# A change to a kernel

A Trainium2 kernel in raw Bass. Each change is traced through the code before it is run; then its result is given, and at the end why.

## The inputs

From the reference program:

~~~python
kernel_name = 'mk_gnn_preln_d4_gnn_r32_c6fd5d'
~~~

The reference program's inputs, by name, type and shape:

~~~text
x: float32 [3125, 64]
src: int32 [103125]
dst: int32 [103125]
edge_attr_64: float32 [103125, 64]
edge_attr_64_n2: float32 [103125, 64]
edge_type_8: int32 [103125]
edge_weight: float32 [103125]
L0_gnn_W_self: float32 [2, 64, 64]
L0_gnn_W_neigh: float32 [2, 64, 64]
L0_gnn_b_neigh: float32 [2, 64]
L1_gnn_a_mu0: float32 [64]
L1_gnn_a_ls0: float32 [64]
L1_gnn_a_mu1: float32 [64]
L1_gnn_a_ls1: float32 [64]
L1_gnn_W0: float32 [64, 64]
L1_gnn_b0: float32 [64]
L1_gnn_W1: float32 [64, 64]
L1_gnn_b1: float32 [64]
L2_gnn_W1l: float32 [64, 320]
L2_gnn_b1l: float32 [320]
L2_gnn_W1r: float32 [64, 320]
L2_gnn_b1r: float32 [320]
L2_gnn_att1: float32 [5, 64]
L2_gnn_bias1: float32 [64]
L2_gnn_W2l: float32 [64, 320]
L2_gnn_b2l: float32 [320]
L2_gnn_W2r: float32 [64, 320]
L2_gnn_b2r: float32 [320]
L2_gnn_att2: float32 [5, 64]
L2_gnn_bias2: float32 [64]
L2_gnn_Wfc: float32 [64, 64]
L2_gnn_bfc: float32 [64]
L3_gnn_W1: float32 [8, 64, 64]
L3_gnn_Q1: float32 [8, 64, 4]
L3_gnn_K1: float32 [8, 64, 4]
L3_gnn_b1: float32 [64]
L3_gnn_W2: float32 [8, 64, 64]
L3_gnn_Q2: float32 [8, 64, 4]
L3_gnn_K2: float32 [8, 64, 4]
L3_gnn_b2: float32 [64]
~~~

## The kernel

This version passes the check below. Parts that the changes do not touch are left out, as marked.

~~~python
import concourse.bass as bass
from concourse import mybir
# ... lines 3 to 8 stand in the diff
P = 128
N = 3125
E = 103125
D = 64
BN = 125
NB = N // BN
C = 128
NCH = 832
NT = 7
NS = NT * P
EP = 125
HALF = 8
U = 2 * HALF
# ... lines 22 to 25 left out
R = 8
HA = 5
HR = 4
# ... lines 29 to 31 left out
SLOPE = 0.2
FAR = -1e30
SRC, SRC_TYPE, BLOCK, DLOC, WEIGHT, SRC_LO, SRC_HI, TYPE = range(8)
assert NCH * C >= E + NB * C and NCH % U == 0 and NS >= NCH
def build(nc, io, out):
    ctx = ExitStack()
    with ctx:
        phase = [0]
        def sb(name, shape, dt=F32, stack=ctx):
            return stack.enter_context(nc.sbuf_tensor(f"{name}_{phase[0]}", shape, dt))
        def pb(name, shape, dt=F32, stack=ctx):
            return stack.enter_context(nc.psum_tensor(f"{name}_{phase[0]}", shape, dt))
        def sem(name):
            return ctx.enter_context(nc.semaphore(name))
# ... lines 46 to 48 left out
        slots = nc.dram_tensor("slots", [NG, P, R * HALF], I32, kind="Internal").ap()
        node_table = nc.dram_tensor("node_table", [N, D], F32, kind="Internal").ap()
        xl_table = nc.dram_tensor("xl_table", [N, HA * D + HA], F32, kind="Internal").ap()
        rel_table = nc.dram_tensor("rel_table", [N * R, D + HR], F32, kind="Internal").ap()
        stash_a = nc.dram_tensor("stash_a", [NG, P, HALF * (HA * D + HA)], F32, kind="Internal").ap()
        stash_r = nc.dram_tensor("stash_r", [NG, P, HALF * (D + HR)], F32, kind="Internal").ap()
# ... lines 55 to 60 stand in the diff
        key = sb("key", [P, NT, C])
        rows = sb("rows", [1, 2, NS], I32)
        bc_n = sb("bc_n", [BN, 9, D])
        bc_big = sb("bc_big", [BN, 4, HA * D])
        att_bc = sb("att_bc", [P, 2, HA * D])
# ... lines 66 to 68 left out
        w2 = sb("w2", [D, 4, HA * D])
# ... lines 70 to 76 left out
        dve_step = sem("dve_step")
        steps = [0]
        def link(ins):
            steps[0] += 1
            ins.then_inc(dve_step, 1)
            nc.vector.wait_ge(dve_step, steps[0])
# ... lines 83 to 101 left out
        with st:
# ... lines 103 to 120 left out
            be = sb("be", [P, 2, NT], F32, st)
# ... lines 122 to 127 left out
            off = sb("off", [P, NT], I32, st)
# ... lines 129 to 144 left out
            with nc.Block() as block:
# ... lines 146 to 212 left out
                def _(pe):
# ... lines 214 to 217 left out
                    for k in range(2):
                        last = nc.tensor.transpose(ps_row[0:NT, k * P:(k + 1) * P], be[:, k, :], ident[:, :])
                    last.then_inc(s_rowsT, 1)
                    pe.wait_ge(s_slotA, 1)
                    for a in range(NREC):
                        if a >= 2:
                            pe.wait_ge(s_slotC, a - 1)
                        for t in range(NT):
                            last = nc.tensor.transpose(ps_turn[:, a % 2, t * P:(t + 1) * P], fin[:, a, t, :], ident[:, :])
                        last.then_inc(s_slotT, 1)
                @block.scalar
                def _(act):
                    act.wait_ge(s_rowsT, 1)
                    nc.scalar.activation(rows7[:, :, :], ps_row[0:NT, 0:2 * P].rearrange("t (k c) -> t k c", k=2),
                                         ACT.Copy).then_inc(s_rowsC, 1)
                    for a in range(NREC):
                        act.wait_ge(s_slotT, a + 1)
                        dest = rec[:, :, a, :] if a in (SRC, SRC_TYPE, BLOCK) else rec[:, :, a, :].bitcast(F32)
                        nc.scalar.activation(dest, ps_turn[:, a % 2, 0:NS].rearrange("p (g e) -> p g e", e=HALF), ACT.Copy).then_inc(s_slotC, 1)
                    act.wait_ge(s_x, 16 * 39)
                    for k in (1, 3):
                        last = nc.scalar.activation(e_ls[:, k, :], e_ls[:, k, :], ACT.Exp)
                    last.then_inc(s_slotC, 1)
                @block.vector
                def _(dve):
# ... lines 243 to 248 stand in the diff
                    link(v.tensor_copy(dst_f[:, :], dst_l[:, :]))
                    for b in range(1, NB):
                        link(v.tensor_scalar(cmp_l[:, :], dst_f[:, :], float(BN * b), None, ALU.is_lt, ALU.add,
                                             accum_out=cnt[:, b:b + 1]))
                    v.tensor_copy(t_f[:, 0:1], part[:, 0:1]).then_inc(s_cnt, 1)
                    dve.wait_ge(s_sum, 1)
                    link(v.tensor_copy(first[:, :], ps_cnt[:, 0:NB + 1]))
                    link(v.tensor_tensor(nb[:, :], first[:, 1:NB + 1], first[:, 0:NB], ALU.subtract))
# ... lines 257 to 349 left out
                    def _(act):
                        norm(act, None, "scalar", tiles)
                    @block.vector
                    def _(dve):
                        norm(None, dve, "vector", tiles)
# ... lines 355 to 358 left out
            def at(self, n):
                return self.base + self.credit + n
# ... lines 361 to 371 left out
        turned_copied = Counted("turned_copied")
# ... lines 373 to 383 left out
        def stage_half(sp, stage, i, h, others=()):
# ... lines 385 to 391 left out
        def gather_loop(pool, stage, G, width, table, field):
            with pool.Fori(0, TURNS) as i:
                for h in range(2):
                    pool.wait_ge(staged[h].sem, staged[h].at(16 * i + 16))
                    pool.sem_inc(pool_seen, 1)
# ... lines 397 to 404 left out
        def zero_sums(ps, zero, banks):
            for k in range(banks):
                nc.tensor.matmul(ps[:, k * BANK:(k + 1) * BANK], zero[:, 0:P], zero[:, :], start=True, stop=True)
        def sum_chunk(ps_sum, S, j, M, width, block):
            return nc.tensor.matmul(ps_sum[0:BN, bass.ds(block * P, width)], S[:, j, :], M,
# ... lines 410 to 412 left out
        def once(name):
            return sem(f"{name}_{phase[0]}")
        dense_ready = Counted("dense_ready")
        turned_b = Counted("blocks_turned")
# ... lines 417 to 423 stand in the diff
                catT = sb("catT", [P, 2, P], F32, es)
                ps_t = pb("ps_t", [P, 2, BANK], F32, es)
                ps_o = pb("ps_o", [P, 2, 2, BANK], F32, es)
                with nc.Block() as block:
                    @block.vector
                    def _(dve):
                        if before is not None:
                            before(dve)
                        dve.sem_inc(dense_ready.sem, 1)
# ... lines 433 to 438 stand in the diff
                    @block.tensor
                    def _(pe):
                        pe.wait_ge(dense_ready.sem, dense_ready.at(1))
                        def turn(b):
                            if b >= 2:
                                pe.wait_ge(copied_b.sem, copied_b.at(b - 1))
                            nc.tensor.transpose(ps_t[0:k, b % 2, 0:BN], cat[:, b, :], ident[0:BN, 0:BN]).then_inc(turned_b.sem, 1)
                        turn(0)
                        for b in range(NB):
# ... lines 448 to 450 left out
                            if b >= 2:
                                pe.wait_ge(taken_b.sem, taken_b.at(b - 1))
                            for n, w in enumerate(pieces):
                                last = nc.tensor.matmul(ps_o[0:BN, b % 2, n, 0:w.shape[1]], catT[0:k, b % 2, 0:BN], w,
                                                        start=True, stop=True)
                            last.then_inc(multiplied_b.sem, 1)
                    @block.scalar
                    def _(act):
                        for b in range(NB):
                            act.wait_ge(turned_b.sem, turned_b.at(b + 1))
                            if b >= 2:
                                act.wait_ge(multiplied_b.sem, multiplied_b.at(b - 1))
                            nc.scalar.activation(catT[0:k, b % 2, 0:BN], ps_t[0:k, b % 2, 0:BN], ACT.Copy).then_inc(copied_b.sem, 1)
                    if sp_program is not None:
# ... lines 465 to 470 stand in the diff
        def bcn(ap):
            return ap.unsqueeze(1).to_broadcast([BN, NB, D])
        def bcd(ap):
            return ap.unsqueeze(2).to_broadcast([BN, NB, D])
        def write_table(tile):
            phase[0] += 1
            written = once("table_written")
            with nc.Block() as block:
                @block.sync
                def _(sp):
                    sp.dma_start(node_table.rearrange("(b p) f -> p b f", p=BN), tile).then_inc(written, 16)
                    sp.wait_ge(written, 16)
        def weighted_sums(SUM, hist):
            phase[0] += 1
            es = ExitStack()
            with es:
# ... lines 487 to 490 left out
                S = sb("onehots", [P, U, BN], F32, es)
# ... lines 492 to 497 left out
                ready, finished, hist_made, hist_stored, hist_loaded = (once(x) for x in (
# ... lines 499 to 514 left out
                    def _(pool):
                        gather_loop(pool, stage, G, D, node_table, SRC)
                    @block.scalar
                    def _(act):
                        with act.Fori(0, TURNS) as i:
                            for h in range(2):
                                act.wait_ge(staged[h].sem, staged[h].at(16 * i + 16))
                                for j in range(HALF * h, HALF * (h + 1)):
                                    act.wait_ge(gathered[j].sem, gathered[j].at(16 * i + 16))
                                    nc.scalar.activation(M[:, j, 0:D], G[:, j, :], ACT.Copy,
                                                         scale=stage_f[:, h, WEIGHT, j % HALF:j % HALF + 1]).then_inc(msg_made.sem, 1)
# ... lines 526 to 573 left out
        def attribute_sums(SUM, attr):
            phase[0] += 1
            es = ExitStack()
            with es:
# ... lines 578 to 581 left out
                S = sb("onehots", [P, U, BN], F32, es)
                zero = sb("zero_bank", [P, BANK], F32, es)
                ps_sum = pb("ps_sum", [P, 7 * BANK], F32, es)
                ready, finished = (once(x) for x in ("set_up", "loop_over"))
# ... lines 586 to 599 left out
                    def _(pool):
                        gather_loop(pool, stage, G, D, node_table, SRC)
# ... lines 602 to 643 left out
            CAT = sb("cat", [BN, NB, 2 * D], F32, ls)
# ... lines 645 to 649 left out
                def before(dve, l=l):
                    v = nc.vector
                    if l == 0:
                        link(v.tensor_scalar(has[:, :], deg_in[:, :], 0.0, None, ALU.is_gt))
                        link(v.tensor_scalar(inv_deg[:, :], deg_in[:, :], 1.0, None, ALU.max))
                        link(v.reciprocal(inv_deg[:, :], inv_deg[:, :]))
                        link(v.tensor_tensor(inv_deg[:, :], inv_deg[:, :], has[:, :], ALU.mult))
                    link(v.tensor_copy(CAT[:, :, 0:D], H[:, :, :]))
                    link(v.tensor_tensor(CAT[:, :, D:2 * D], SUM[:, :, 0:D], bcd(inv_deg[:, :]), ALU.mult))
                def take(dve, b, ps):
                    return nc.vector.tensor_copy(H[:, b, :], ps[:, 0, 0:D])
                def after(dve, l=l):
                    v = nc.vector
                    link(v.tensor_tensor(H[:, :, :], H[:, :, :], bcn(bc_n[:, l, :]), ALU.add))
                    if l == 0:
                        link(v.tensor_scalar(H[:, :, :], H[:, :, :], 0.0, None, ALU.max))
                    else:
                        link(v.tensor_tensor(X[:, :, :], X[:, :, :], H[:, :, :], ALU.add))
# ... lines 668 to 681 left out
                def _(dve):
                    v = nc.vector
                    link(v.tensor_scalar(norm_of[:, 0, :], deg_out[:, :], 1.0, None, ALU.max))
                    v.tensor_scalar(norm_of[:, 1, :], deg_in[:, :], 1.0, None, ALU.max).then_inc(roots, 1)
                    dve.wait_ge(roots, 2)
                    link(v.reciprocal(norm_of[:, :, :], norm_of[:, :, :]))
                    for k, deg in enumerate((deg_out, deg_in)):
                        link(v.tensor_scalar(has[:, :], deg[:, :], 0.0, None, ALU.is_gt))
                        link(v.tensor_tensor(norm_of[:, k, :], norm_of[:, k, :], has[:, :], ALU.mult))
                    link(v.tensor_tensor(H[:, :, :], H[:, :, :], bcd(norm_of[:, 0, :]), ALU.mult))
                @block.scalar
                def _(act):
                    act.wait_ge(roots, 1)
                    nc.scalar.activation(norm_of[:, :, :], norm_of[:, :, :], ACT.Sqrt).then_inc(roots, 1)
# ... lines 696 to 699 left out
                def before(dve, l=l):
                    v = nc.vector
                    link(v.tensor_tensor(AGG[:, :, :], SUM[:, :, 0:D], bcn(e_ls[:, 2 * l, :]), ALU.mult))
                    link(v.tensor_tensor(H[:, :, :], SUM[:, :, D:2 * D], bcn(e_ls[:, 2 * l + 1, :]), ALU.mult))
                    link(v.tensor_tensor(AGG[:, :, :], AGG[:, :, :], H[:, :, :], ALU.add))
                    link(v.tensor_tensor(AGG[:, :, :], AGG[:, :, :], bcd(norm_of[:, 1, :]), ALU.mult))
                def take(dve, b, ps):
                    return nc.vector.tensor_copy(H[:, b, :], ps[:, 0, 0:D])
                def after(dve, l=l):
                    v = nc.vector
                    link(v.tensor_tensor(H[:, :, :], H[:, :, :], bcn(bc_n[:, 2 + l, :]), ALU.add))
                    if l == 0:
                        link(v.tensor_scalar(H[:, :, :], H[:, :, :], 0.0, None, ALU.max))
                        link(v.tensor_tensor(H[:, :, :], H[:, :, :], bcd(norm_of[:, 0, :]), ALU.mult))
                    else:
                        link(v.tensor_reduce(red[:, :], H[:, :, :], AX, ALU.max))
                        link(v.tensor_tensor(H[:, :, :], H[:, :, :], bcd(red[:, :]), ALU.subtract))
# ... lines 717 to 719 left out
                def _(act):
                    nc.scalar.activation(H[:, :, :], H[:, :, :], ACT.Exp).then_inc(exps, 1)
                @block.vector
                def _(dve):
                    v = nc.vector
                    dve.wait_ge(exps, 1)
                    link(v.tensor_reduce(red[:, :], H[:, :, :], AX, ALU.add))
                    link(v.reciprocal(red[:, :], red[:, :]))
                    link(v.tensor_tensor(H[:, :, :], H[:, :, :], bcd(red[:, :]), ALU.mult))
                    link(v.tensor_tensor(X[:, :, :], X[:, :, :], H[:, :, :], ALU.add))
        masks_dram = nc.dram_tensor("masks", [P, 4 * NS], F32, kind="Internal").ap()
        row_masks_dram = nc.dram_tensor("row_masks", [HA, 6 * NS], F32, kind="Internal").ap()
        PEN_L, PEN_R, CONT, LAST = range(4)
        ROW_L, ROW_R, ROW_C, LINK_L, LINK_R, LINK_C = range(6)
        def segments_phase():
            phase[0] += 1
            es = ExitStack()
            with es:
# ... lines 738 to 748 left out
                with nc.Block() as block:
# ... lines 750 to 781 left out
                    def _(pe):
# ... lines 783 to 794 left out
                        for t in range(NT):
                            last = nc.tensor.transpose(ps_c[:, t * HA:(t + 1) * HA], link_n[:, t * P:(t + 1) * P], ident[0:HA, 0:HA])
                        last.then_inc(links_turned, 1)
                    @block.sync
                    def _(sp):
                        sp.wait_ge(masks_made, 1)
                        sp.dma_start(masks_dram, masks[:, :, :, :].rearrange("p m t c -> p (m t c)")).then_inc(masks_stored, 16)
                        sp.dma_start(row_masks_dram, row_m[:, :, :].rearrange("p m c -> p (m c)")).then_inc(masks_stored, 16)
                        sp.wait_ge(masks_stored, 32)
# ... lines 804 to 815 left out
        def softmax_phase(SCORE, heads, leaky, with_self):
            phase[0] += 1
            es = ExitStack()
            with es:
# ... lines 820 to 834 left out
                with nc.Block() as block:
                    @block.sync
                    def _(sp):
                        sp.dma_start(masks[:, :, :].rearrange("p m c -> p (m c)"), masks_dram).then_inc(sm_masks_in.sem, 16)
                        sp.dma_start(row_m[:, :, :].rearrange("p m c -> p (m c)"), row_masks_dram).then_inc(sm_masks_in.sem, 16)
                        sp.wait_ge(sm_masks_in.sem, sm_masks_in.at(32))
                    @block.tensor
                    def _(pe):
                        for n in range(len(fields)):
                            if n >= 2:
                                pe.wait_ge(sm_copied_in.sem, sm_copied_in.at(n - 1))
                            for t in range(NT):
                                last = nc.tensor.transpose(ps_t[:, n % 2, t * P:(t + 1) * P], SCORE[:, t * P:(t + 1) * P, n], ident[:, :])
                            last.then_inc(sm_turned_in.sem, 1)
                        for n, (tile, at) in enumerate(rounds):
                            pe.wait_ge(sm_ends_made.sem, sm_ends_made.at(n + 1))
                            for t in range(NT):
                                last = nc.tensor.transpose(ps_r[0:heads, t * P:(t + 1) * P], by_chunk(tile)[:, :, t, at], ident[:, :])
                            last.then_inc(sm_ends_turned.sem, 1)
                            pe.wait_ge(sm_carry_made.sem, sm_carry_made.at(n + 1))
                            for t in range(NT):
                                last = nc.tensor.transpose(ps_c[:, t * heads:(t + 1) * heads], carry[:, t * P:(t + 1) * P],
# ... lines 857 to 859 left out
                        for n, (tile, h) in enumerate(fields):
                            if n >= 2:
                                pe.wait_ge(sm_copied_out.sem, sm_copied_out.at(n - 1))
                            for t in range(NT):
                                last = nc.tensor.transpose(ps_t[:, n % 2, t * P:(t + 1) * P], tile[:, h, t * P:(t + 1) * P], ident[:, :])
                            last.then_inc(sm_turned_out.sem, 1)
                    @block.scalar
                    def _(act):
                        for n, (tile, h) in enumerate(fields):
                            act.wait_ge(sm_turned_in.sem, sm_turned_in.at(n + 1))
                            nc.scalar.activation(tile[:, h, :], ps_t[:, n % 2, 0:NS], ACT.Copy).then_inc(sm_copied_in.sem, 1)
                        for n, tile in enumerate((A, AS) if with_self else (A,)):
                            act.wait_ge(sm_exp_asked.sem, sm_exp_asked.at(n + 1))
                            nc.scalar.activation(tile[:, :, :], tile[:, :, :], ACT.Exp).then_inc(sm_exp_made.sem, 1)
                        for n in range(len(fields)):
                            act.wait_ge(sm_turned_out.sem, sm_turned_out.at(n + 1))
                            nc.scalar.activation(SCORE[:, :, n], ps_t[:, n % 2, 0:NS], ACT.Copy).then_inc(sm_copied_out.sem, 1)
                    @block.vector
                    def _(dve):
# ... lines 879 to 881 left out
                        def from_left(out_t, in_t, mask, op0, op1, start):
                            for h in range(heads):
                                last = v.tensor_tensor_scan(out_t[:, h, :], masks[:, mask, :], in_t[:, h, :], start, op0, op1)
                            link(last)
                        def from_right(out_t, in_t):
                            for h in range(heads):
                                last = v.tensor_tensor_scan(out_t[:, h, back], masks[:, PEN_R, back], in_t[:, h, back], FAR, ALU.add, ALU.max)
# ... lines 889 to 942 left out
                        dve.sem_inc(sm_out_made.sem, 1)
# ... lines 944 to 952 left out
        reduced = Counted("scores_reduced", 4)
        scored = Counted("scores_kept", 4)
# ... lines 955 to 965 stand in the diff
            act.dma_start(stash[bass.ds(2 * i + h, 1), :, :].rearrange("o p r -> (o p) r"),
                          G[:, HALF * h:HALF * (h + 1), 0:width].rearrange("p c f -> p (c f)")).then_inc(stashed[h].sem, 16)
        def pair_scores(SCORE, XR, l):
            phase[0] += 1
            FA = HA * D
            GW = FA + HA
            PW = FA + 2 * HA
            es = ExitStack()
            with es:
# ... lines 975 to 985 stand in the diff
                    def _(sp):
                        def stage_next(i, h):
                            sp.dma_start(stage[:, h, :, :].rearrange("p a e -> p (a e)"),
                                         slots[bass.ds(2 * i + h, 1), :, :].rearrange("o p r -> (o p) r")).then_inc(staged[h].sem, 16)
                        stage_next(0, 0)
                        stage_next(0, 1)
                        with sp.Fori(0, TURNS) as i:
                            for h in range(2):
                                for j in range(HALF * h, HALF * (h + 1)):
                                    sp.wait_ge(gathered[j].sem, gathered[j].at(16 * i + 16))
                                    sp.sem_inc(sp_seen, 1)
                                sp.dma_start(stash_a[bass.ds(2 * i + h, 1), :, :].rearrange("o p r -> (o p) r"),
                                             G[:, HALF * h:HALF * (h + 1), :].rearrange("p c f -> p (c f)")).then_inc(stashed[h].sem, 16)
                                sp.wait_ge(chunk_done.sem, chunk_done.at(i * U + HALF * (h + 1)))
                                sp.sem_inc(sp_seen, 1)
# ... lines 1001 to 1005 left out
                    def _(pool):
                        with pool.Fori(0, TURNS) as i:
                            for h in range(2):
# ... lines 1009 to 1011 left out
                                pool.sem_inc(pool_seen, 1)
# ... lines 1013 to 1017 left out
                    def _(pe):
# ... lines 1019 to 1024 left out
                        def turn(i, last_turn):
                            for h in range(2):
                                pe.wait_ge(staged[h].sem, staged[h].at(16 * i + 16))
                                pe.sem_inc(pe_seen, 1)
                                for q in range(HALF):
# ... lines 1030 to 1032 left out
                                    if q % 2 == 0:
                                        pair = 8 * i + j // 2
                                        pe.wait_ge(z_made.sem, z_made.at(pair - 1))
# ... lines 1036 to 1043 stand in the diff
                                        turn_next(i + h, 1 - h, q // 6)
                        turn_next(0, 0, 0)
                        turn_next(0, 0, 1)
# ... lines 1047 to 1050 left out
                    def _(act):
                        def keep_self(i, p):
# ... lines 1053 to 1056 left out
                            nc.scalar.activation(RED[:, 2 * p:2 * p + 2, 1:3, :], ps_Z[:, p % 2, :, FA:PW].rearrange("p c (k h) -> p c k h", h=HA),
                                                 ACT.Copy).then_inc(self_kept.sem, 1)
                        def turn(i, last_turn):
                            for p in range(8):
# ... lines 1061 to 1063 left out
                                nc.scalar.activation(Z[:, p % 4, :, :], Z[:, p % 4, :, :], ACT.Relu, scale=1.0 - SLOPE).then_inc(leaky_made.sem, 1)
# ... lines 1065 to 1073 left out
                    def _(dve):
                        v = nc.vector
                        def onehots(i, h):
# ... lines 1077 to 1133 left out
                for c, n in ((onehot_made, 2 * TURNS), (chunk_done, NCH), (turned, 4 * TURNS), (turned_copied, 4 * TURNS), (dest_made, NCH // 2),
# ... lines 1135 to 1137 left out
        def relation_scores(SCORE, XQ):
            phase[0] += 1
            FR = D + HR
            es = ExitStack()
            with es:
# ... lines 1143 to 1154 stand in the diff
                    def _(sp):
                        with sp.Fori(0, TURNS) as i:
                            for h in range(2):
                                stage_half(sp, stage, i, h, (stashed[h],))
                        for c in stashed:
                            sp.wait_ge(c.sem, c.at(16 * TURNS))
                    @block.gpsimd
                    def _(pool):
                        gather_loop(pool, stage, G, FR, rel_table, SRC_TYPE)
                    @block.tensor
                    def _(pe):
                        for c, n in ((chunk_done, U), (reduced, 4), (stashed[0], 16), (stashed[1], 16)):
                            nc.tensor.nop().then_inc(c.sem, n)
                        with pe.Fori(0, TURNS) as i:
                            for h in range(2):
                                pe.wait_ge(staged[h].sem, staged[h].at(16 * i + 16))
                                pe.sem_inc(pe_seen, 1)
                                pe.wait_ge(onehot_made.sem, onehot_made.at(2 * i + h + 1))
                                turn_onehots(pe, S, ps_T, h)
                                for q in range(HALF):
                                    j = HALF * h + q
                                    if q % 4 == 0:
# ... lines 1177 to 1184 stand in the diff
                        with act.Fori(0, TURNS) as i:
                            for h in range(2):
                                copy_turned(act, ST, ps_T, i, h, 0)
                                copy_turned(act, ST, ps_T, i, h, 1)
                                stash_half(act, G, FR, stash_r, i, h)
                    @block.vector
                    def _(dve):
                        v = nc.vector
                        link(v.memset(SCORE[:, NCH:NS, :], 0.0))
                        with dve.Fori(0, TURNS) as i:
                            for h in range(2):
                                dve.wait_ge(staged[h].sem, staged[h].at(16 * i + 16))
                                make_onehots(dve, stage_f, S, h).then_inc(onehot_made.sem, 1)
                                v.tensor_tensor(T1[:, h, :, :], pos[:, 0:R].unsqueeze(1).to_broadcast([P, HALF, R]),
                                                stage_f[:, h, TYPE, :].unsqueeze(2).to_broadcast([P, HALF, R]), ALU.is_equal).then_inc(leaky_made.sem, 1)
                                dve.wait_ge(leaky_made.sem, leaky_made.at(2 * i + h + 1))
                                dve.wait_ge(dest_made.sem, dest_made.at(2 * i + h + 1))
                                v.tensor_tensor(PQ[:, h, :, :, :], ps_Q[:, h, 0:HALF * R * HR].rearrange("p (c r h) -> p c r h", r=R, h=HR),
                                                T1[:, h, :, :].unsqueeze(3).to_broadcast([P, HALF, R, HR]), ALU.mult).then_inc(mult_made.sem, 1)
                                dve.wait_ge(mult_made.sem, mult_made.at(2 * i + h + 1))
                                v.tensor_reduce(RED[:, h, :, :], PQ[:, h, :, :, :].rearrange("p c r h -> p c h r"), AX, ALU.add).then_inc(reduced.sem, 1)
# ... lines 1206 to 1215 left out
        def shared_sums(SUM, SCORE, heads, width, stash, with_self):
# ... lines 1217 to 1219 left out
            with es:
# ... lines 1221 to 1223 left out
                S = sb("onehots", [P, U, BN], F32, es)
# ... lines 1225 to 1228 left out
                ready, finished = (once(x) for x in ("set_up", "loop_over"))
                with nc.Block() as block:
                    @block.sync
                    def _(sp):
                        with sp.Fori(0, TURNS) as i:
                            for h in range(2):
                                stage_half(sp, stage, i, h)
                                sp.dma_start(G[:, HALF * h:HALF * (h + 1), :].rearrange("p c f -> p (c f)"),
                                             stash[bass.ds(2 * i + h, 1), :, :].rearrange("o p r -> (o p) r")).then_inc(loaded[h].sem, 16)
# ... lines 1238 to 1261 left out
                    def _(pe):
# ... lines 1263 to 1265 left out
                        with pe.Fori(0, TURNS) as i:
                            for h in range(2):
                                pe.wait_ge(staged[h].sem, staged[h].at(16 * i + 16))
                                pe.sem_inc(pe_seen, 1)
                                for q in range(HALF):
# ... lines 1271 to 1276 left out
                                    sum_chunk(ps_sum, S, j, M[:, j, :], out_w, at[q % 4]).then_inc(chunk_done.sem, 1)
# ... lines 1278 to 1287 left out
        for l in range(2):
            FA = HA * D
            GW = FA + HA
            PW = FA + 2 * HA
            ls = ExitStack()
            with ls:
                phase[0] += 1
# ... lines 1295 to 1330 stand in the diff
                shared_sums(SUM, SCORE, HA, GW, stash_a, True)
                phase[0] += 1
                xt = ExitStack()
                with xt:
                    XL = sb("xl_again", [BN, NB, GW], F32, xt)
                    lone = sb("lone", [BN, NB], F32, xt)
                    own = sb("own", [BN, NB, D], F32, xt)
                    xl_back = once("xl_back")
                    with nc.Block() as block:
                        @block.sync
                        def _(sp):
                            sp.dma_start(XL[:, :, :], xl_table.rearrange("(b p) f -> p b f", p=BN)).then_inc(xl_back, 16)
# ... lines 1343 to 1356 left out
        with AGG_s:
            def take(dve, b, ps):
                v = nc.vector
                return v.tensor_tensor(H[:, b, :], ps[:, 0, 0:D], bc_n[:, 6, :], ALU.add)
            def after(dve):
                link(nc.vector.tensor_tensor(X[:, :, :], X[:, :, :], H[:, :, :], ALU.add))
            dense(H[:, :, :], D, [wfc[:, :]], take, None, after)
        norm_phase()
        for l in range(2):
            FR = D + HR
            ls = ExitStack()
            with ls:
                phase[0] += 1
# ... lines 1370 to 1389 stand in the diff
                                         T3[:, :, :, :].rearrange("p b r w -> p b (r w)")).then_inc(rel_stored, 16)
                            sp.wait_ge(rel_stored, 16)
                        dense(H[:, :, :], D, [w3[:, l, :, :].rearrange("p r f -> p (r f)"), wkq[:, l, :, :, :].rearrange("p k r h -> p (k r h)")],
                              take, None, after, store)
                    relation_scores(SCORE, XQ)
                softmax_phase(SCORE, HR, True, False)
                SUM = sb("sums", [BN, NB, D], F32, ls)
                shared_sums(SUM, SCORE, HR, FR, stash_r, False)
                with nc.Block() as block:
                    @block.vector
                    def _(dve):
                        v = nc.vector
                        link(v.tensor_tensor(H[:, :, :], SUM[:, :, :], bcn(bc_n[:, 7 + l, :]), ALU.add))
                        if l == 0:
                            link(v.tensor_scalar(H[:, :, :], H[:, :, :], 0.0, None, ALU.max))
                        else:
                            link(v.tensor_tensor(X[:, :, :], X[:, :, :], H[:, :, :], ALU.add))
# ... lines 1407 to 1409 left out
            def _(sp):
                sp.dma_start(out.rearrange("(b p) f -> p b f", p=BN), X[:, :, :]).then_inc(s_out, 16)
                sp.wait_ge(s_out, 16)
# ... lines 1413 to 1436 left out
~~~

## The check

Each version is built for the chip and then run in the instruction-level simulator with its race detector on. The run must end, and the outputs must be finite and agree with the reference within bounds. A version can fail by a data race, a semaphore race, a deadlock, NaN or inf, wrong values, a read of memory that it has not written, or a refusal by the build. The simulator fills memory that was never written with NaN and refuses most reads of bytes that still belong to an earlier tile.

## Change 1, to the kernel above

~~~diff
--- before.py
+++ after.py
@@ -3,6 +3,7 @@
 from concourse.alu_op_type import AluOpType as ALU
 from contextlib import ExitStack
 F32 = mybir.dt.float32
+BF16 = mybir.dt.bfloat16
 I32 = mybir.dt.int32
 ACT = mybir.ActivationFunctionType
 AX = mybir.AxisListType.X
@@ -55,6 +56,7 @@
         X = sb("X", [BN, NB, D])
         H = sb("H", [BN, NB, D])
         ident = sb("ident", [P, P])
+        ident_b = sb("ident_b", [P, P], BF16)
         ones = sb("ones", [P, P])
         pos = sb("pos", [P, P])
         part = sb("part", [P, 1])
@@ -243,6 +245,7 @@
                     v = nc.vector
                     dve.wait_ge(s_const, 4)
                     link(v.tensor_scalar(ident[:, :], pos[:, :], part[:, 0:1], None, ALU.is_equal))
+                    link(v.tensor_copy(ident_b[:, :], ident[:, :]))
                     dve.wait_ge(s_dst, 16)
                     v.memset(cnt[:, 0:1], 0.0)
                     v.memset(cnt[:, NB:NB + 1], float(E // EP))
@@ -417,7 +420,7 @@
         copied_b = Counted("blocks_copied")
         multiplied_b = Counted("blocks_multiplied")
         taken_b = Counted("blocks_taken")
-        def dense(cat, k, pieces, take, before=None, after=None, sp_program=None):
+        def dense(cat, k, pieces, take, before=None, after=None, sp_program=None, between=None, pool_program=None):
             phase[0] += 1
             es = ExitStack()
             with es:
@@ -433,6 +436,8 @@
                         for b in range(NB):
                             dve.wait_ge(multiplied_b.sem, multiplied_b.at(b + 1))
                             take(dve, b, ps_o[0:BN, b % 2, :, :]).then_inc(taken_b.sem, 1)
+                            if between is not None:
+                                between(dve, b)
                         if after is not None:
                             dve.wait_ge(taken_b.sem, taken_b.at(NB))
                             after(dve)
@@ -465,6 +470,10 @@
                         @block.sync
                         def _(sp):
                             sp_program(sp)
+                    if pool_program is not None:
+                        @block.gpsimd
+                        def _(pool):
+                            pool_program(pool)
                 dense_ready.over(1)
                 for c in (turned_b, copied_b, multiplied_b, taken_b):
                     c.over(NB)
@@ -955,11 +964,11 @@
         def turn_onehots(pe, S, ps_T, h, banks=(0, 1)):
             for k in banks:
                 for q in range(4):
-                    last = nc.tensor.transpose(ps_T[0:BN, k, q, :], S[:, HALF * h + 4 * k + q, :], ident[:, :])
+                    last = nc.tensor.transpose(ps_T[0:BN, k, q, :], S[:, HALF * h + 4 * k + q, :], ident_b[:, :])
                 last.then_inc(turned.sem, 1)
         def copy_turned(act, ST, ps_T, i, h, k):
             act.wait_ge(turned.sem, turned.at(4 * i + 2 * h + k + 1))
-            nc.scalar.activation(ST[0:BN, HALF * h + 4 * k:HALF * h + 4 * k + 4, :], ps_T[0:BN, k, :, :], ACT.Copy).then_inc(turned_copied.sem, 1)
+            nc.scalar.activation(ST[0:BN, HALF * h + 4 * k:HALF * h + 4 * k + 4, :], ps_T[0:BN, k, 0:4, :], ACT.Copy).then_inc(turned_copied.sem, 1)
         def stash_half(act, G, width, stash, i, h):
             for j in range(HALF * h, HALF * (h + 1)):
                 act.wait_ge(gathered[j].sem, gathered[j].at(16 * i + 16))
@@ -975,11 +984,11 @@
                 stage = sb("stage", [P, 2, R, HALF], I32, es)
                 stage_f = stage[:, :, :, :].bitcast(F32)
                 G = sb("gathered_rows", [P, U, GW], F32, es)
-                S = sb("onehots", [P, U, BN], F32, es)
-                ST = sb("onehots_turned", [P, U, P], F32, es)
+                S = sb("onehots", [P, U, BN], BF16, es)
+                ST = sb("onehots_turned", [P, U, P], BF16, es)
                 Z = sb("z", [P, 4, 2, FA], F32, es)
                 RED = sb("scores_half", [P, U, 3, HA], F32, es)
-                ps_T = pb("ps_T", [P, 2, 4, P], F32, es)
+                ps_T = pb("ps_T", [P, 2, 8, P], BF16, es)
                 ps_Z = pb("ps_Z", [P, 2, 2, BANK], F32, es)
                 with nc.Block() as block:
                     @block.sync
@@ -1036,8 +1045,9 @@
                                         pe.wait_ge(self_kept.sem, self_kept.at(pair - 1))
                                     if q % 4 == 0:
                                         pe.wait_ge(turned_copied.sem, turned_copied.at(4 * i + 2 * h + q // 4 + 1))
-                                    last = nc.tensor.matmul(ps_Z[:, (j // 2) % 2, j % 2, 0:PW], ST[0:BN, j, :],
-                                                            XR[:, bass.ds(at[q % 4] * PW, PW)], start=True, stop=True)
+                                    for k in range(3):
+                                        last = nc.tensor.matmul(ps_Z[:, (j // 2) % 2, j % 2, 0:PW], ST[0:BN, j, :],
+                                                                XR[:, k, bass.ds(at[q % 4] * PW, PW)], start=k == 0, stop=k == 2)
                                     if q % 2:
                                         last.then_inc(dest_made.sem, 1)
                                     if q in (5, 7) and not (last_turn and h):
@@ -1143,12 +1153,12 @@
                 stage = sb("stage", [P, 2, R, HALF], I32, es)
                 stage_f = stage[:, :, :, :].bitcast(F32)
                 G = sb("gathered_rows", [P, U, FR], F32, es)
-                S = sb("onehots", [P, U, BN], F32, es)
-                ST = sb("onehots_turned", [P, U, P], F32, es)
+                S = sb("onehots", [P, U, BN], BF16, es)
+                ST = sb("onehots_turned", [P, U, P], BF16, es)
                 T1 = sb("onehots_type", [P, 2, HALF, R], F32, es)
                 PQ = sb("picked", [P, 2, HALF, R, HR], F32, es)
                 RED = sb("query_scores", [P, 2, HALF, HR], F32, es)
-                ps_T = pb("ps_T", [P, 2, 4, P], F32, es)
+                ps_T = pb("ps_T", [P, 2, 8, P], BF16, es)
                 ps_Q = pb("ps_Q", [P, 2, BANK], F32, es)
                 with nc.Block() as block:
                     @block.sync
@@ -1177,8 +1187,9 @@
                                         at = load_blocks(stage[:, h], q)
                                     if q % 4 == 0:
                                         pe.wait_ge(turned_copied.sem, turned_copied.at(4 * i + 2 * h + q // 4 + 1))
-                                    last = nc.tensor.matmul(ps_Q[:, h, q * R * HR:(q + 1) * R * HR], ST[0:BN, j, :],
-                                                            XQ[:, bass.ds(at[q % 4] * (R * HR), R * HR)], start=True, stop=True)
+                                    for k in range(3):
+                                        last = nc.tensor.matmul(ps_Q[:, h, q * R * HR:(q + 1) * R * HR], ST[0:BN, j, :],
+                                                                XQ[:, k, bass.ds(at[q % 4] * (R * HR), R * HR)], start=k == 0, stop=k == 2)
                                 last.then_inc(dest_made.sem, 1)
                     @block.scalar
                     def _(act):
@@ -1295,36 +1306,77 @@
                 SCORE = sb("score", [P, NS, 2 * HA], F32, ls)
                 xs = ExitStack()
                 with xs:
-                    XR = sb("xr", [BN, NB * PW], F32, xs)
-                    XRv = XR[:, :].rearrange("p (b f) -> p b f", f=PW)
+                    XR = sb("xr_parts", [BN, 3, NB * PW], BF16, xs)
+                    BG = 5
                     xt = ExitStack()
                     with xt:
-                        XL = sb("xl", [BN, NB, GW], F32, xt)
-                        TMP = sb("own_z", [BN, NB // 5, FA], F32, xt)
-                        xl_stored = once("xl_stored")
-                        xl_made = once("xl_made")
-                        def take(dve, b, ps, l=l, XL=XL, XRv=XRv):
-                            nc.vector.tensor_tensor(XL[:, b, 0:FA], ps[:, 0, 0:FA], bc_big[:, 2 * l, :], ALU.add)
-                            return nc.vector.tensor_tensor(XRv[:, b, 0:FA], ps[:, 1, 0:FA], bc_big[:, 2 * l + 1, :], ALU.add)
-                        def after(dve, l=l, XL=XL, XRv=XRv, TMP=TMP, xl_made=xl_made):
+                        XLg = sb("xl", [BN, 2, BG, GW], F32, xt)
+                        XRg = sb("xr", [BN, 2, BG, PW], F32, xt)
+                        TMP = sb("own_z", [BN, BG, FA], F32, xt)
+                        WA = sb("weights_att", [D, 2, GW], F32, xt)
+                        BA = sb("biases_att", [BN, 2, GW], F32, xt)
+                        xl_stored, own_made, high_made, high_off, mid_made, mid_off, low_made = (once(x) for x in (
+                            "xl_stored", "own_scores_made", "high_parts_made", "high_parts_off", "mid_parts_made", "mid_parts_off", "low_parts_made"))
+                        def parts(k, g):
+                            return XR[:, k, g * BG * PW:(g + 1) * BG * PW].rearrange("p (b f) -> p b f", f=PW)
+                        def before(dve):
                             v = nc.vector
-                            n = NB // 5
-                            for g in range(5):
-                                bs = slice(g * n, (g + 1) * n)
-                                for rows_of in (XL, XRv):
-                                    link(v.tensor_tensor(TMP[:, :, :], rows_of[:, bs, 0:FA], att_bc[0:BN, l, :].unsqueeze(1).to_broadcast([BN, n, FA]), ALU.mult))
-                                    link(v.tensor_reduce(rows_of[:, bs, FA:GW], TMP[:, :, :].rearrange("p b (h f) -> p b h f", f=D), AX, ALU.add))
-                                    link(v.tensor_scalar(rows_of[:, bs, FA:GW], rows_of[:, bs, FA:GW], SLOPE, None, ALU.mult))
-                                link(v.tensor_tensor(TMP[:, :, :], XL[:, bs, 0:FA], XRv[:, bs, 0:FA], ALU.add))
-                                link(v.scalar_tensor_tensor(TMP[:, :, :], TMP[:, :, :], SLOPE, TMP[:, :, :], ALU.mult, ALU.max))
-                                link(v.tensor_tensor(TMP[:, :, :], TMP[:, :, :], att_bc[0:BN, l, :].unsqueeze(1).to_broadcast([BN, n, FA]), ALU.mult))
-                                link(v.tensor_reduce(XRv[:, bs, GW:PW], TMP[:, :, :].rearrange("p b (h f) -> p b h f", f=D), AX, ALU.add))
-                            dve.sem_inc(xl_made, 1)
-                        def store(sp, XL=XL, xl_made=xl_made, xl_stored=xl_stored):
-                            sp.wait_ge(xl_made, 1)
-                            sp.dma_start(xl_table.rearrange("(b p) f -> p b f", p=BN), XL[:, :, :]).then_inc(xl_stored, 16)
-                            sp.wait_ge(xl_stored, 16)
-                        dense(H[:, :, :], D, [w2[:, 2 * l, :], w2[:, 2 * l + 1, :]], take, None, after, store)
+                            for k in range(2):
+                                for wide, given, n in ((WA, w2, D), (BA, bc_big, BN)):
+                                    link(v.tensor_copy(wide[:, k, 0:FA], given[:, 2 * l + k, :]))
+                                    link(v.tensor_tensor(TMP[0:n, 0, :], wide[:, k, 0:FA], att_bc[0:n, l, :], ALU.mult))
+                                    link(v.tensor_reduce(wide[:, k, FA:GW], TMP[0:n, 0, :].rearrange("p (h f) -> p h f", f=D), AX, ALU.add))
+                                    link(v.tensor_scalar(wide[:, k, FA:GW], wide[:, k, FA:GW], SLOPE, None, ALU.mult))
+                        def take(dve, b, ps):
+                            g = b // BG
+                            if b % BG == 0 and g >= 2:
+                                dve.wait_ge(xl_stored, 16 * (g - 1))
+                                dve.wait_ge(low_made, g - 1)
+                            nc.vector.tensor_tensor(XRg[:, g % 2, b % BG, 0:GW], ps[:, 1, 0:GW], BA[:, 1, :], ALU.add).then_inc(dve_step, 1)
+                            steps[0] += 1
+                            return nc.vector.tensor_tensor(XLg[:, g % 2, b % BG, :], ps[:, 0, 0:GW], BA[:, 0, :], ALU.add)
+                        def take_off(dve, made, g, k, off):
+                            dve.wait_ge(made, g + 1)
+                            nc.vector.tensor_tensor(XRg[:, g % 2, :, :], XRg[:, g % 2, :, :], parts(k, g), ALU.subtract).then_inc(off, 1)
+                        def between(dve, b):
+                            if b % BG != BG - 1:
+                                return
+                            v = nc.vector
+                            g = b // BG
+                            xl, xr = XLg[:, g % 2, :, :], XRg[:, g % 2, :, :]
+                            if g >= 1:
+                                take_off(dve, high_made, g - 1, 0, high_off)
+                            dve.wait_ge(dve_step, steps[0])
+                            dve.wait_ge(taken_b.sem, taken_b.at(b + 1))
+                            link(v.tensor_tensor(TMP[:, :, :], xl[:, :, 0:FA], xr[:, :, 0:FA], ALU.add))
+                            link(v.scalar_tensor_tensor(TMP[:, :, :], TMP[:, :, :], SLOPE, TMP[:, :, :], ALU.mult, ALU.max))
+                            link(v.tensor_tensor(TMP[:, :, :], TMP[:, :, :], att_bc[0:BN, l, :].unsqueeze(1).to_broadcast([BN, BG, FA]), ALU.mult))
+                            link(v.tensor_reduce(xr[:, :, GW:PW], TMP[:, :, :].rearrange("p b (h f) -> p b h f", f=D), AX, ALU.add))
+                            dve.sem_inc(own_made, 1)
+                            if g >= 1:
+                                take_off(dve, mid_made, g - 1, 1, mid_off)
+                        def after(dve):
+                            take_off(dve, high_made, NB // BG - 1, 0, high_off)
+                            take_off(dve, mid_made, NB // BG - 1, 1, mid_off)
+                        def split(pool):
+                            def part(k, g, ready, made):
+                                pool.wait_ge(ready, g + 1)
+                                nc.gpsimd.tensor_copy(parts(k, g), XRg[:, g % 2, :, :]).then_inc(made, 1)
+                            part(0, 0, own_made, high_made)
+                            for g in range(1, NB // BG):
+                                part(1, g - 1, high_off, mid_made)
+                                part(0, g, own_made, high_made)
+                                part(2, g - 1, mid_off, low_made)
+                            part(1, NB // BG - 1, high_off, mid_made)
+                            part(2, NB // BG - 1, mid_off, low_made)
+                        def store(sp):
+                            for g in range(NB // BG):
+                                if g >= 1:
+                                    sp.wait_ge(xl_stored, 16 * g)
+                                sp.wait_ge(taken_b.sem, taken_b.at((g + 1) * BG))
+                                sp.dma_start(xl_table.rearrange("(b p) f -> p b f", p=BN)[:, g * BG:(g + 1) * BG, :], XLg[:, g % 2, :, :]).then_inc(xl_stored, 16)
+                            sp.wait_ge(xl_stored, 16 * (NB // BG))
+                        dense(H[:, :, :], D, [WA[:, 0, :], WA[:, 1, :]], take, before, after, store, between, split)
                     pair_scores(SCORE, XR, l)
                 softmax_phase(SCORE, HA, False, True)
                 SUM = sb("sums", [BN, NB, D + HA], F32, ls)
@@ -1370,20 +1422,26 @@
                 SCORE = sb("score", [P, NS, HR], F32, ls)
                 xs = ExitStack()
                 with xs:
-                    XQ = sb("queries", [BN, NB * R * HR], F32, xs)
-                    XQv = XQ[:, :].rearrange("p (b f) -> p b f", b=NB)
+                    XQ = sb("query_parts", [BN, 3, NB * R * HR], BF16, xs)
                     xt = ExitStack()
                     with xt:
                         T3 = sb("rel_rows", [BN, NB, R, FR], F32, xt)
+                        Q3 = sb("queries", [BN, NB * R * HR], F32, xt)
+                        Q3v = Q3[:, :].rearrange("p (b f) -> p b f", b=NB)
                         rel_made = once("rel_made")
                         rel_stored = once("rel_stored")
-                        def take(dve, b, ps, T3=T3, XQv=XQv):
+                        def take(dve, b, ps, T3=T3, Q3v=Q3v):
                             v = nc.vector
                             v.tensor_copy(T3[:, b, :, 0:D], ps[:, 0, :].rearrange("p (r f) -> p r f", f=D))
                             v.tensor_copy(T3[:, b, :, D:FR], ps[:, 1, 0:R * HR].rearrange("p (r h) -> p r h", h=HR))
-                            return v.tensor_copy(XQv[:, b, :], ps[:, 1, R * HR:2 * R * HR])
-                        def after(dve, rel_made=rel_made):
+                            return v.tensor_copy(Q3v[:, b, :], ps[:, 1, R * HR:2 * R * HR])
+                        def after(dve, rel_made=rel_made, XQ=XQ, Q3=Q3):
                             dve.sem_inc(rel_made, 1)
+                            v = nc.vector
+                            for k in range(3):
+                                link(v.tensor_copy(XQ[:, k, :], Q3[:, :]))
+                                if k < 2:
+                                    link(v.tensor_tensor(Q3[:, :], Q3[:, :], XQ[:, k, :], ALU.subtract))
                         def store(sp, T3=T3, rel_made=rel_made, rel_stored=rel_stored):
                             sp.wait_ge(rel_made, 1)
                             sp.dma_start(rel_table.rearrange("(b p r) w -> p b (r w)", p=BN, r=R),
~~~

### Trace

1. The hunks in order.
 - Adds `BF16`.
 - Adds `ident_b` [128,128] bf16 (256 B a partition), with one linked DVE copy after `ident`.
 - `dense` gains `between` (DVE, after each `take`) and `pool_program` (a GpSimd block).
 - `turn_onehots` uses `ident_b`; `copy_turned` reads `ps_T[0:BN, k, 0:4, :]`.
 - `pair_scores`: `S`, `ST`, `ps_T` become bf16, `ps_T` being [128,2,8,128]; each destination matmul becomes three with start at k=0 and stop at k=2.
 - `relation_scores`: the same on `ps_Q` with `XQ[:, k, ...]`.
 - GAT layers: `XR` becomes [125,3,8250] bf16; new `XLg`, `XRg` (two slots of five blocks), `WA`, `BA`, seven semaphores, and programs on DVE, GpSimd and SP.
 - Relational layers: `XQ` becomes three bf16 parts, made from a new `Q3`.

2. `ident_b`: `link(v.tensor_copy(ident_b...))` follows the linked write of `ident`, and its readers are phases later. `link` counts `steps[0]` while building, so the extra step shifts every later wait on `dve_step` equally. Closed.

3. Are the bf16 transposes legal? Input `S[:, ...]` is [128,125] bf16, identity is bf16, output [125,128] bf16. The Trainium skill's PSUM page states that a transpose writes its input dtype, and that 2-byte elements go in pairs to one 4-byte word. Each output run is 128 elements at an offset of 256·q bytes, so every pair is an aligned word. Eight rows of 256 B make 2048 B, so k = 0 and 1 still take one bank each, and the bank-wise waits on `turned` and `turned_copied` keep their meaning. ScalarE reads rows 0..3, exactly those written, and writes bf16 to SBUF. The unused rows 4..7 are never read.

4. Accumulation in `ps_Z`: pair and parity choose one bank, 330 fp32 columns. k=0 clears and overwrites, k=1 and 2 add, and only the last of the odd chunk increments `dest_made`. In `ps_Q` eight groups share bank h. Does q=1's start destroy q=0? It clears bits only, q=0's three matmuls have all been issued, and matmuls complete in program order; q=0's data stay and are not added to again. The half's increment follows q=7, k=2. Operands: `ST` bf16 with `XR`/`XQ` bf16, 125 partitions on both, N = 330 or 32. Closed.

5. Values: a one-hot is exact in bf16. Three bf16 parts, each the rounding of the previous fp32 remainder, carry about 24 bits, and the products accumulate in fp32. No reduction writes bf16. The attention columns move into the weights: `WA[:, k, FA:GW]` is SLOPE times the sum over f of W·att, and `BA` does the same to the bias. That equals the removed reduction over `XL` and `XRv`. The own score still comes from `max(SLOPE*t, t)` times att into `GW:PW`.

6. `before`: `w2` has 64 partitions, so `TMP[0:64, 0, :]`; `bc_big` has 125. Every instruction is linked, including reuse of `TMP`. The PE waits on `dense_ready`, whose `sem_inc` follows the last link wait, so `WA` is complete. Matmul width is 325 in a 512-column bank, and `take` reads `0:GW`, 325. Closed.

7. `take` for group 0, b=0..4: `XRg[:,0,b,0:325]` increments `dve_step` and `steps[0]`; `XLg` increments `taken_b`. At b=4 `between` waits on `dve_step` at the running total and `taken_b.at(5)`. Could a later increment satisfy that wait early? All come from DVE and the value is the total issued, so none can. The group's `ps_o` reads precede the PE's rewrite: the taken increment is on the second read, and the VectorE queue is strict FIFO with a flush between operations as the Trainium skill describes. VectorE's visibility warning concerns reads of earlier writes, and those here have waits.

8. Handshake with GpSimd, by hand:
 - b=4: own score written, `own_made`=1. GpSimd part(0,0) makes `high_made`=1 and then waits for `high_off`≥1.
 - b=9: DVE waits `high_made`≥1, subtracts, `high_off`=1; own score of group 1, `own_made`=2; waits `mid_made`≥1.
 - GpSimd part(1,0) needs only `high_off`=1, giving `mid_made`=1; then part(0,1), with `own_made`=2, gives `high_made`=2. It waits `mid_off`≥1.
 - DVE subtracts, `mid_off`=1; GpSimd part(2,0), `low_made`=1.
 - b=10, g=2: DVE waits `low_made`≥1 and `xl_stored`≥16. Both can be met.
 - g=4 needs `low_made`≥3: part(2,2), whose `mid_off`=3 came at b=19. Met.
 - At b=24 `high_off`=4 and `mid_off`=4; `after` raises both to 5, with `high_made`=5 from part(0,4) and `mid_made`=5 from part(1,4). The last part(2,4) ends before the block does.
No cycle.

9. Memory in the handshake. Slot 0 is rewritten by group 2's `take`: the last reader of group 0 is part(2,0), and `low_made`≥1 covers it. The two subtracts on a group are ordered through `high_off`, GpSimd, `mid_made`. While GpSimd reads slot (g-1)%2, DVE fills slot g%2. `parts(k, g)` is written by GpSimd before DVE subtracts it, under `high_made` or `mid_made`. All `XRg` columns exist at part 0: 0..324 by `take`, 325..329 by the reduce linked before `own_made`. GpSimd touches SBUF only, and each core reads its own partitions.

10. `store`: group g waits `taken_b.at(5(g+1))`, and group g≥1 also `xl_stored`≥16g, so only one DMA is ever in flight on that semaphore. Does DVE's wait of 16(g-1) mix two DMAs? Store g-1 is issued only after 16(g-1) has been reached, so the value certifies stores 0..g-2; slot g%2 is free. SP's progress depends only on DVE's earlier takes and on its own earlier stores. The last wait is 80, matching five stores.

11. Relational `after`: it runs after `taken_b.at(NB)`, so `Q3` is filled. Copy, subtract, copy, subtract, copy are all linked. SP reads `T3` at that time, not `Q3`. `XQ` is allocated outside `xt` and survives into `relation_scores`.

12. Space: `XR` grows from 33000 to 49500 B; in `pair_scores` `S` and `ST` shrink from 16192 to 8096. There `G` 20800, `Z` 10240, `RED` 960, `stage` 512, `S`+`ST` 8096, `XR` 49500 and `SCORE` 35840 make 125948 B. In the dense part `XLg` 13000, `XRg` 13200, `TMP` 6400 and `WA`+`BA` 5200 make 37800, less than the removed 38900, beside `XR`. The printed permanent tiles add roughly 40 to 60 KB against about 208 KiB. The remaining tiles are left out, but the margin is wide. PSUM bank counts do not change.

13. Unclosed matters: the total of semaphores (ten more over two layers) and the PE registers for three dynamic offsets in place of one rest on lines left out. Nothing printed shows a limit reached.

14. The riskiest new access is `take`'s rewrite of an `XRg` slot that GpSimd still splits; `dve.wait_ge(low_made, g - 1)` closes it. No fault was found, so the forecast is that the version passes, with some doubt left for builder limits.

Verdict before the run: it passes the check (chance of passing: 83 in 100).

### Result

The version passed the check.

## Why change 1 passed

A near version failed with a semaphore race:

~~~text
SemaphoreRace: DVE (I-4227) waits for semaphore $219 xl_stored_17 >= 16, which can be met by SP (I-4553) (incremented it to 16) and also by SP (I-4555) (incremented it to 32): on hardware the wait may pass after either.
~~~

From that version to this one:

~~~diff
--- before.py
+++ after.py
@@ -1372,4 +1372,6 @@
                         def store(sp):
                             for g in range(NB // BG):
+                                if g >= 1:
+                                    sp.wait_ge(xl_stored, 16 * g)
                                 sp.wait_ge(taken_b.sem, taken_b.at((g + 1) * BG))
                                 sp.dma_start(xl_table.rearrange("(b p) f -> p b f", p=BN)[:, g * BG:(g + 1) * BG, :], XLg[:, g % 2, :, :]).then_inc(xl_stored, 16)
~~~

The place most easily broken is the reuse of a two-slot `XLg` buffer that SP stores to DRAM. For group g ≥ 2, `take` waits `dve.wait_ge(xl_stored, 16 * (g - 1))` before it overwrites slot g%2. That value means "store g-2 has landed" only if store g-1 cannot also add to the semaphore before store g-2 has landed.

`store` secures this with `if g >= 1: sp.wait_ge(xl_stored, 16 * g)`. Store 1 is not issued until 16 has been reached, so 16 can come from store 0 alone; the same holds up to store 4, and the last wait is 80.

The near version lacks exactly those two lines. There stores 0 and 1 could be in flight together, and the message says that DVE's wait for `xl_stored_17 >= 16` can be met by I-4553 (to 16) or I-4555 (to 32). The counts 16 and 32 are those of the first two stores, 0 and 1. The DMA page of the Trainium skill gives the hazard on the chip: two DMAs in flight on one semaphore can fill the count before the first has landed, and completion is not FIFO.

The splitter's reuse of `XRg` is closed by `dve.wait_ge(low_made, g - 1)`, whose (g-1)th increment comes from GpSimd's part(2, g-2).

The trace in hindsight. The forecast was right. Step 10 decided it: one store in flight, so 16(g-1) certifies stores 0 to g-2. Steps 8 and 9 close the `XRg` handshake.

The sums of step 12 hold: `SCORE` is 896·10·4 = 35840, 20800+10240+960+512+8096+49500+35840 = 125948, and 16192 and 8096 are `S` and `ST` together before and after. Step 12's "roughly 40 to 60 KB" for permanent tiles is a guess over partly left-out lines, and is not settled by a sum; the build's acceptance settles the space.

Step 13 rested on left-out lines; the pass settles semaphores and registers for this build.

To carry over. When a whole-tensor store is cut into per-slot stores that share one semaphore, check that each store is issued only after the previous one's full count or after the reuse wait that counts up to the previous one, or that each slot has its own semaphore.
